# A change to a kernel

A Trainium2 kernel in raw Bass. Each change is traced through the code before it is run; then its result is given, and at the end why.

## The inputs

From the reference program:

~~~python
kernel_name = 'mk_rec_standalone_d1_rec_r8_981db7'
_drawn_inputs = setup_inputs
def setup_inputs(seed: int=0):
    np.random.seed(seed)
    _w = jnp.asarray
    def _rec_inputs():
        import jax
        import jax.numpy as jnp
        _rk = jax.random.key(seed)
        r_query = -9.80646e-05 + 1.00041 * jax.random.normal(jax.random.fold_in(_rk, 1), (2048, 128), jnp.float32)
        r_keys = -9.97791e-05 + 0.999858 * jax.random.normal(jax.random.fold_in(_rk, 2), (2048, 200, 128), jnp.float32)
        r_mask = jax.random.randint(jax.random.fold_in(_rk, 3), (2048, 200), 0, 2, jnp.int32)
        return (r_query, r_keys, r_mask)
    r_query, r_keys, r_mask = _rec_inputs()
    def _L0_rec_setup():
        import jax, jax.numpy as jnp
        import numpy as np
        EMBED_DIM = 128
        HIDDEN_DIM = 64
        BATCH = 512
        SEQ_LEN = 200
        NEG_INF = -1000000000.0
        key = jax.random.key(seed)
        ks = jax.random.split(key, 9)
        d, h = (EMBED_DIM, HIDDEN_DIM)
        query = jax.random.normal(ks[0], (BATCH, d), dtype=jnp.float32)
        keys = jax.random.normal(ks[1], (BATCH, SEQ_LEN, d), dtype=jnp.float32)
        mask = jax.random.randint(ks[2], (BATCH, SEQ_LEN), 0, 2, dtype=jnp.int32)
        s1 = 1.0 / np.sqrt(4 * d)
        s2 = 1.0 / np.sqrt(h)
        W1 = jax.random.uniform(ks[3], (4 * d, h), jnp.float32, -s1, s1)
        b1 = jax.random.uniform(ks[4], (h,), jnp.float32, -s1, s1)
        W2 = jax.random.uniform(ks[5], (h, h), jnp.float32, -s2, s2)
        b2 = jax.random.uniform(ks[6], (h,), jnp.float32, -s2, s2)
        W3 = jax.random.uniform(ks[7], (h, 1), jnp.float32, -s2, s2)
        b3 = jax.random.uniform(ks[8], (1,), jnp.float32, -s2, s2)
        return {'query': query, 'keys': keys, 'mask': mask, 'W1': W1, 'b1': b1, 'W2': W2, 'b2': b2, 'W3': W3, 'b3': b3}
    _L0_rec_all = _L0_rec_setup()
    _L0_rec_in = {k: v for k, v in _L0_rec_all.items() if k in ('W1', 'b1', 'W2', 'b2', 'W3', 'b3')}
    del _L0_rec_all
    return {'r_query': r_query, 'r_keys': r_keys, 'r_mask': r_mask, 'L0_rec_W1': _L0_rec_in['W1'], 'L0_rec_b1': _L0_rec_in['b1'], 'L0_rec_W2': _L0_rec_in['W2'], 'L0_rec_b2': _L0_rec_in['b2'], 'L0_rec_W3': _L0_rec_in['W3'], 'L0_rec_b3': _L0_rec_in['b3']}
def setup_inputs(seed=0):
    import zlib
    import numpy as np
    out = dict(_drawn_inputs(seed))
    spreads = {}
    factors = {'L0_rec_b1': 8.0, 'L0_rec_b2': 2.989}
    for name, (base, spread) in spreads.items():
        noise = np.random.default_rng([zlib.crc32(name.encode()), seed]).standard_normal(out[name].shape)
        drawn = base * np.exp(spread * noise) if base else spread * noise
        out[name] = jnp.asarray(drawn.astype(out[name].dtype))
    for name, factor in factors.items():
        out[name] = (out[name] * factor).astype(out[name].dtype)
    return out
~~~

## The kernel

This version passes the check below.

~~~python
from contextlib import ExitStack
import concourse.bass as bass
from concourse import mybir
from concourse.alu_op_type import AluOpType as ALU
F32 = mybir.dt.float32
F32R = mybir.dt.float32r
I32 = mybir.dt.int32
U8 = mybir.dt.uint8
ACT = mybir.ActivationFunctionType
AX = mybir.AxisListType
P = 128
NEG_INF = -1000000000.0
def din_attention(nc, query, keys, mask, w1, b1, w2, b2, w3, b3, out):
    B, S, D = keys.shape
    H = w2.shape[0]
    CB = 16
    TOK = CB * S
    J = TOK // P
    R = P // CB
    NCH = B // CB
    GC = 2
    NG = NCH // GC
    RING = 8
    GI = RING // GC
    ITERS = NCH // RING
    Q = 4
    QR = CB // Q
    PAIRS = QR // 2
    QT = QR * S // 2
    TSPLIT = [4, 4, 4, 4, 3, 3, 3]
    NT = len(TSPLIT)
    TSTART = [sum(TSPLIT[:t]) for t in range(NT)]
    CONV = len(TSPLIT)
    LAST = NCH + 6
    SUMS = [(5, 1, range(0, 8)), (6, 0, range(8, 16)), (6, 1, range(16, J))]
    assert D == P and R * J == S and sum(TSPLIT) == J and 2 * H == P
    keys_c = keys.rearrange("(n i) s d -> n (i s d)", i=CB).rearrange("n (p f) -> n p f", p=P)
    mask_g = mask.rearrange("(h g c q v) s -> h q c v g s", h=2, c=GC, q=Q, v=QR)
    out_g = out.rearrange("(g c i) d -> g c i d", c=GC, i=CB)
    with ExitStack() as ctx:
        def sb(name, shape, dt=F32):
            return ctx.enter_context(nc.sbuf_tensor(name, shape, dt))
        def ps(name):
            return ctx.enter_context(nc.psum_tensor(name, [P, 512], F32))
        def sem(name):
            return ctx.enter_context(nc.semaphore(name))
        ring = sb("ring", [P, RING, J * D])
        kt = sb("kt", [P, 2, J, P])
        we = sb("we", [P, 2, CB, H])
        h1 = sb("h1", [P, 2, QT])
        h1_hi = sb("h1_hi", [P, Q, QT], F32R)
        h1_lo = sb("h1_lo", [P, Q, QT], F32R)
        h2 = sb("h2", [P, 2, CB // 2, S])
        qt = sb("qt", [P, B])
        bias1 = sb("bias1", [P, B // 2])
        w1_sb = sb("w1_sb", [P, 4, H])
        w_key = sb("w_key", [P, H])
        w_query = sb("w_query", [P, H])
        w2_sb = sb("w2_sb", [P, P])
        w2_hi = sb("w2_hi", [P, P], F32R)
        w2_lo = sb("w2_lo", [P, P], F32R)
        w3_col = sb("w3_col", [P, 1])
        w3_sb = sb("w3_sb", [P, GC * PAIRS, 32])
        b1_sb = sb("b1_sb", [P, 1])
        b2_sb = sb("b2_sb", [P, 1])
        b3_sb = sb("b3_sb", [P, 1])
        ident = sb("ident", [P, P])
        own = sb("own", [P, CB])
        dropped = sb("dropped", [P, NG, S], U8)
        drop = sb("drop", [P, 2, S], U8)
        neg = sb("neg", [P, S])
        sc = sb("sc", [P, 2, S])
        pr = sb("pr", [P, 2, S])
        nmax = sb("nmax", [P, 2])
        rsum = sb("rsum", [P, 2])
        rinv = sb("rinv", [P, 2])
        pn = sb("pn", [P, 2, GC, J])
        pw = sb("pw", [P, 2, GC, J, CB])
        oh = sb("oh", [P, D])
        osb = sb("osb", [P, 2, D])
        q_nat = h2[:, :, :, :].rearrange("p a b s -> p (a b s)")[:, 0:B // P * D].rearrange(
            "p (n d) -> p n d", d=D)
        mstage = ring[:, RING - 4:RING, :].rearrange("p a f -> p (a f)").bitcast(I32)[:, :].rearrange(
            "p (g s) -> p g s", s=S)
        ps_t = [ps("ps_t0"), ps("ps_t1")]
        ps_1 = [ps("ps_10"), ps("ps_11")]
        ps_2 = [ps("ps_20"), ps("ps_21")]
        ps_s = ps("ps_s")
        ps_o = ps("ps_o")
        query_loaded = sem("query_loaded")
        weights_loaded = sem("weights_loaded")
        w2_cleared = sem("w2_cleared")
        stage_cleared = sem("stage_cleared")
        stage_cleared2 = sem("stage_cleared2")
        mask_loaded = sem("mask_loaded")
        mask_done = sem("mask_done")
        keys_loaded = [sem(f"keys_loaded{i}") for i in range(RING)]
        ident_ready = sem("ident_ready")
        consts = sem("consts")
        pool_chain = sem("pool_chain")
        w1_ready = sem("w1_ready")
        q_transposed = sem("q_transposed")
        q_copied = sem("q_copied")
        qw_done = sem("qw_done")
        bias1_ready = sem("bias1_ready")
        t_done = sem("t_done")
        kt_copied = sem("kt_copied")
        we_ready = sem("we_ready")
        we_mult = sem("we_mult")
        drop_ready = sem("drop_ready")
        l1_done = sem("l1_done")
        relu1_done = sem("relu1_done")
        hi_done = sem("hi_done")
        lo_done = sem("lo_done")
        l2_done = sem("l2_done")
        relu2_done = sem("relu2_done")
        l3_done = sem("l3_done")
        scores_copied = sem("scores_copied")
        masked = sem("masked")
        max_ready = sem("max_ready")
        exp_done = sem("exp_done")
        rinv_ready = sem("rinv_ready")
        probs_ready = sem("probs_ready")
        spread = [sem(f"spread{i}") for i in range(2)]
        pw_ready = sem("pw_ready")
        out_done = sem("out_done")
        half_copied = sem("half_copied")
        out_ready = sem("out_ready")
        stored = [sem(f"stored{i}") for i in range(2)]
        def wait(eng, s, it, per, const):
            v = it * per + const
            if not isinstance(v, int) or v > 0:
                eng.wait_ge(s, v)
        def steps(eng, body):
            for sl in range(RING):
                body(0, sl)
            with eng.Fori(1, ITERS) as it:
                for sl in range(RING):
                    body(it, sl)
            for sl in range(LAST - NCH):
                body(ITERS, sl)
        def real(it, off, n, per):
            return not isinstance(it, int) or 0 <= it * per + off < n
        block = ctx.enter_context(nc.Block())
        @block.sync
        def _(sp):
            sp.dma_start(q_nat, query.rearrange("(n p) d -> p n d", p=P)).then_inc(query_loaded, 16)
            sp.dma_start(w1_sb[:, :, :], w1.rearrange("(b d) h -> d b h", d=D)).then_inc(query_loaded, 16)
            def index(v):
                return v if isinstance(v, int) else sp.snap(v)
            def load(n, sl):
                sp.dma_start(ring[:, sl, :], keys_c[n]).then_inc(keys_loaded[sl], 16)
            load(0, 0)
            sp.wait_ge(weights_loaded, 16 * 9)
            for sl in range(1, RING - 4):
                load(sl, sl)
            sp.wait_ge(stage_cleared, 1)
            sp.wait_ge(stage_cleared2, 1)
            for half in range(2):
                for q in range(Q):
                    for c in range(GC):
                        p0 = 32 * q + QR * c
                        sp.dma_start(mstage[p0:p0 + QR, half * NG // 2:(half + 1) * NG // 2, :],
                                     mask_g[half, q, c]).then_inc(mask_loaded, 16)
            sp.wait_ge(mask_done, CONV)
            for sl in range(RING - 4, RING):
                load(sl, sl)
            def store(it, gl):
                par = gl % 2
                g = index(it * GI + gl)
                wait(sp, out_ready, it, GI, gl + 1)
                for c in range(GC):
                    sp.dma_start(out_g[g, c], osb[32 * c:32 * c + CB, par, :]).then_inc(stored[par], 16)
            def group(it, gl, first=False, loads=True):
                par = gl % 2
                wait(sp, probs_ready, it, GI, gl + 1)
                for q in range(Q):
                    for c in range(GC):
                        p0 = 32 * q + QR * c
                        sp.dma_start(pn[32 * q:32 * q + 32, par, c, :],
                                     pr[p0:p0 + QR, par, :].rearrange("v (r j) -> v r j", j=J)
                                     ).then_inc(spread[par], 16)
                if first:
                    return
                n = [it * RING + GC * gl + RING - GC + c for c in range(GC)]
                if loads:
                    n = [index(v) for v in n]
                wait(sp, out_done, it, GI, gl)
                for c in range(GC):
                    if loads:
                        load(n[c], (GC * gl + RING - GC + c) % RING)
                store(it, gl - 1)
            for gl in range(GI):
                group(0, gl, first=gl == 0)
            with sp.Fori(1, ITERS - 1) as it:
                for gl in range(GI):
                    group(it, gl)
            for gl in range(GI):
                group(ITERS - 1, gl, loads=gl == 0)
            store(ITERS - 1, GI - 1)
            for par in range(2):
                sp.wait_ge(stored[par], 16 * GC * NG // 2)
        @block.gpsimd
        def _(pool):
            nc.gpsimd.memset(ident[:, :], 0.0).then_inc(pool_chain, 1)
            nc.gpsimd.memset(own[:, :], 1.0).then_inc(pool_chain, 1)
            pool.wait_ge(pool_chain, 2)
            nc.gpsimd.affine_select(out=ident[:, :], in_=ident[:, :], compare_op=ALU.not_equal, fill=1.0,
                                    base=0, pattern=[[-1, P]], channel_multiplier=1).then_inc(ident_ready, 1)
            nc.gpsimd.memset(ring[:, RING - 2:RING, :].rearrange("p a f -> p (a f)"), 0.0).then_inc(stage_cleared2, 1)
            nc.gpsimd.affine_select(out=own[:, :], in_=own[:, :], compare_op=ALU.is_ge, fill=0.0,
                                    base=0, pattern=[[-R, CB]], channel_multiplier=1).then_inc(pool_chain, 1)
            pool.wait_ge(pool_chain, 3)
            nc.gpsimd.affine_select(out=own[:, :], in_=own[:, :], compare_op=ALU.is_ge, fill=0.0,
                                    base=R - 1, pattern=[[R, CB]], channel_multiplier=-1).then_inc(pool_chain, 1)
            pool.wait_ge(pool_chain, 4)
            pool.wait_ge(w1_ready, 2)
            pool.wait_ge(q_copied, 4)
            def weights(it, off):
                par = off % 2
                if isinstance(it, int):
                    qc = qt[:, (it * RING + off) * CB:(it * RING + off + 1) * CB]
                else:
                    qc = qt[:, bass.ds(it * (RING * CB) + off * CB, CB)]
                wait(pool, l1_done, it, RING * Q, Q * (off - 1))
                nc.gpsimd.tensor_tensor(we[:, par], w1_sb[:, 3:4, :].to_broadcast([P, CB, H]),
                                        qc.unsqueeze(2).to_broadcast([P, CB, H]), ALU.mult).then_inc(we_mult, 1)
                wait(pool, we_mult, it, RING, off + 1)
                nc.gpsimd.tensor_tensor(we[:, par], we[:, par], w_key[:, :].unsqueeze(1).to_broadcast([P, CB, H]),
                                        ALU.add).then_inc(we_ready, 1)
            def spread_probs(it, gl, par):
                wait(pool, spread[par], it, GI // 2 * 16 * Q * GC, (gl // 2 + 1) * 16 * Q * GC)
                wait(pool, out_done, it, GI, gl - 1)
                for c in range(GC):
                    ins = nc.gpsimd.tensor_tensor(pw[:, par, c], pn[:, par, c, :].unsqueeze(2).to_broadcast([P, J, CB]),
                                                  own[:, :].unsqueeze(1).to_broadcast([P, J, CB]), ALU.mult)
                ins.then_inc(pw_ready, 1)
            def take_mask(it, gl):
                if isinstance(it, int):
                    part = dropped[:, it * GI + gl, :]
                else:
                    part = dropped[:, bass.ds(it * GI + gl, 1), :].rearrange("p a s -> p (a s)")
                if isinstance(it, int) and it == 0 and gl == 0:
                    pool.wait_ge(mask_done, CONV)
                wait(pool, masked, it, GI, gl - 1)
                nc.gpsimd.tensor_copy(drop[:, gl % 2, :], part).then_inc(drop_ready, 1)
            def body(it, sl):
                if real(it, sl, NCH, RING):
                    weights(it, sl)
                gl = (sl - 3) // GC
                if sl % GC == 1 and real(it, gl, NG, GI):
                    take_mask(it, gl)
                gl = (sl - 4) // GC
                if sl % GC == 0 and real(it, gl, NG, GI):
                    spread_probs(it, gl, gl % 2)
            steps(pool, body)
        @block.scalar
        def _(act):
            act.wait_ge(w2_cleared, 1)
            act.dma_start(w2_sb[0:H, 0:H], w2).then_inc(weights_loaded, 16)
            act.dma_start(w2_sb[H:P, H:P], w2).then_inc(weights_loaded, 16)
            for half in range(2):
                p0 = half * H
                act.dma_start(w3_col[p0:p0 + H, :], w3).then_inc(weights_loaded, 16)
                act.dma_start(b1_sb[p0:p0 + H, :], b1.rearrange("(h a) -> h a", a=1)).then_inc(weights_loaded, 16)
                act.dma_start(b2_sb[p0:p0 + H, :], b2.rearrange("(h a) -> h a", a=1)).then_inc(weights_loaded, 16)
            act.dma_start(b3_sb[:, :], b3.rearrange("(h a) -> h a", a=1).to_broadcast([P, 1])).then_inc(weights_loaded, 16)
            act.wait_ge(weights_loaded, 16 * 9)
            for n in range(B // 2 // 512):
                act.wait_ge(qw_done, n + 1)
                nc.scalar.activation(bias1[:, 512 * n:512 * (n + 1)], ps_1[n % 2][:, :], ACT.Identity,
                                     bias=b1_sb[:, :]).then_inc(bias1_ready, 1)
            act.wait_ge(bias1_ready, B // 2 // 512)
            def relu1(it, m):
                wait(act, l1_done, it, RING * Q, m + 1)
                wait(act, lo_done, it, RING * Q, m - 1)
                for u in range(PAIRS):
                    if isinstance(it, int):
                        pair = (it * RING * Q + m) * PAIRS + u
                        bias = bias1[:, pair:pair + 1]
                    else:
                        bias = bias1[:, bass.ds(it * (RING * Q * PAIRS) + m * PAIRS + u, 1)]
                    ins = nc.scalar.activation(h1[:, m % 2, u * S:(u + 1) * S], ps_1[m % 2][:, u * S:(u + 1) * S],
                                               ACT.Relu, bias=bias)
                ins.then_inc(relu1_done, 1)
            def high_part(it, m):
                wait(act, relu1_done, it, RING * Q, m + 1)
                nc.scalar.activation(h1_hi[:, m % Q, :], h1[:, m % 2, :], ACT.Copy).then_inc(hi_done, 1)
            def relu2(it, m):
                wait(act, l2_done, it, RING * Q, m + 1)
                off = m // Q
                if m % Q == 0:
                    wait(act, l3_done, it, RING, off - 1)
                nc.scalar.activation(h2[:, off % 2, PAIRS * (m % Q):PAIRS * (m % Q + 1), :],
                                     ps_2[m % 2][:, 0:QT].rearrange("p (u s) -> p u s", s=S),
                                     ACT.Relu, bias=b2_sb[:, :]).then_inc(relu2_done, 1)
            def copy_scores(it, gl):
                wait(act, l3_done, it, RING, GC * (gl + 1))
                wait(act, exp_done, it, GI, gl - 1)
                nc.scalar.activation(sc[:, gl % 2, :].rearrange("p (r j) -> p r j", j=J),
                                     ps_s[:, 0:S].rearrange("p (j r) -> p r j", r=R),
                                     ACT.Identity, bias=b3_sb[:, :]).then_inc(scores_copied, 1)
            def exps(it, gl):
                par = gl % 2
                wait(act, max_ready, it, GI, gl + 1)
                wait(act, spread[par], it, GI // 2 * 16 * Q * GC, (gl // 2) * 16 * Q * GC)
                nc.scalar.activation(pr[:, par, :], sc[:, par, :], ACT.Exp, bias=nmax[:, par:par + 1],
                                     accum_out=rsum[:, par:par + 1]).then_inc(exp_done, 1)
            def copy_half(it, gl):
                wait(act, out_done, it, GI, gl + 1)
                wait(act, out_ready, it, GI, gl)
                nc.scalar.activation(oh[0:32 + CB, :], ps_o[64:96 + CB, 0:D], ACT.Copy).then_inc(half_copied, 1)
            def body(it, sl):
                for half in range(2):
                    m = Q * (sl - 1) + 2 * half
                    fresh = real(it, sl - 1, NCH, RING)
                    before = real(it, m - 2, NCH * Q, RING * Q)
                    softmax = sl % GC == 1 and half == 1 and real(it, (sl - 3) // GC, NG, GI)
                    if fresh:
                        relu1(it, m)
                        relu1(it, m + 1)
                    if sl % GC == 1 and half == 0 and real(it, (sl - 7) // GC, NG, GI):
                        copy_half(it, (sl - 7) // GC)
                    if fresh:
                        high_part(it, m)
                    if softmax:
                        copy_scores(it, (sl - 3) // GC)
                    if before:
                        relu2(it, m - 2)
                        relu2(it, m - 1)
                    if fresh:
                        high_part(it, m + 1)
                    if softmax:
                        exps(it, (sl - 3) // GC)
            steps(act, body)
        @block.tensor
        def _(pe):
            pe.wait_ge(ident_ready, 1)
            pe.wait_ge(query_loaded, 32)
            for n in range(B // P // 4):
                if n >= 2:
                    pe.wait_ge(q_copied, n - 1)
                for t in range(4):
                    mm = pe.transpose(ps_t[n % 2][:, t * P:(t + 1) * P], q_nat[:, 4 * n + t, :], ident[:, :])
                mm.then_inc(q_transposed, 1)
            pe.wait_ge(w1_ready, 2)
            pe.wait_ge(q_copied, B // P // 4)
            for n in range(B // 2 // 512):
                for half in range(2):
                    mm = pe.matmul(ps_1[n % 2][half * H:(half + 1) * H, :], w_query[:, :],
                                   qt[:, 1024 * n + half:1024 * (n + 1):2], start=True, stop=True)
                mm.then_inc(qw_done, 1)
            pe.wait_ge(bias1_ready, B // 2 // 512)
            pe.wait_ge(weights_loaded, 16 * 9)
            pe.wait_ge(consts, 3)
            def transposes(it, sl, t):
                n = NT * sl + t
                if t == 0:
                    pe.wait_ge(keys_loaded[sl], (it + 1) * 16)
                wait(pe, kt_copied, it, RING * NT, n - 1)
                for a in range(TSPLIT[t]):
                    j = TSTART[t] + a
                    mm = pe.transpose(ps_t[n % 2][:, a * P:(a + 1) * P], ring[:, sl, j * D:(j + 1) * D], ident[:, :])
                mm.then_inc(t_done, 1)
            def layer1(it, m):
                off = m // Q
                if m % Q == 0:
                    wait(pe, kt_copied, it, RING * NT, NT * (off + 1))
                    wait(pe, we_ready, it, RING, off + 1)
                wait(pe, relu1_done, it, RING * Q, m)
                for n in (m, m + 1):
                    for u in range(PAIRS):
                        for half in range(2):
                            i = QR * (n % Q) + 2 * u + half
                            mm = pe.matmul(ps_1[n % 2][half * H:(half + 1) * H, u * S:(u + 1) * S],
                                           we[:, off % 2, i, :], kt[:, off % 2, :, R * i:R * (i + 1)],
                                           start=True, stop=True)
                    mm.then_inc(l1_done, 1)
            def layer2(it, m, between):
                wait(pe, lo_done, it, RING * Q, m + 2)
                for k in (m, m + 1):
                    bank, n = ps_2[k % 2][:, 0:QT], k % Q
                    pe.matmul(bank, w2_hi[:, :], h1_hi[:, n, :], start=True, stop=False)
                    pe.matmul(bank, w2_hi[:, :], h1_lo[:, n, :], start=False, stop=False)
                    pe.matmul(bank, w2_lo[:, :], h1_hi[:, n, :], start=False, stop=True).then_inc(l2_done, 1)
                    if k == m:
                        between()
            def layer3(it, off):
                wait(pe, relu2_done, it, RING * Q, Q * (off + 1))
                c = off % GC
                if c == 0:
                    wait(pe, scores_copied, it, GI, off // GC)
                for u in range(PAIRS):
                    for q in range(Q):
                        mm = pe.matmul(ps_s[32 * q:32 * q + 32, 0:S], w3_sb[:, PAIRS * c + u, :],
                                       h2[:, off % 2, PAIRS * q + u, :],
                                       start=(c == 0 and u == 0), stop=(c == GC - 1 and u == PAIRS - 1))
                mm.then_inc(l3_done, 1)
            def weighted_sum(it, gl, js):
                par = gl % 2
                if js[0] == 0:
                    wait(pe, pw_ready, it, GI, gl + 1)
                    wait(pe, out_ready, it, GI, gl)
                for j in js:
                    for c in range(GC):
                        p0 = 64 * (j % 2) + 32 * c
                        slot = (GC * gl + c) % RING
                        mm = pe.matmul(ps_o[p0:p0 + CB, 0:D], pw[:, par, c, j, :], ring[:, slot, j * D:(j + 1) * D],
                                       start=(j < 2), stop=(j >= J - 2))
                if js[-1] == J - 1:
                    mm.then_inc(out_done, 1)
            def body(it, sl):
                for half in range(2):
                    m = Q * (sl - 1) + 2 * half
                    tiles = [0, 1, 2, 3] if half == 0 else [4, 5, 6]
                    def transpose_next():
                        if tiles and real(it, sl, NCH, RING):
                            transposes(it, sl, tiles.pop(0))
                    if half == 0:
                        transpose_next()
                    if real(it, sl - 1, NCH, RING):
                        layer1(it, m)
                    if half == 1:
                        transpose_next()
                    if half == 1 and real(it, sl - 2, NCH, RING):
                        layer3(it, sl - 2)
                    transpose_next()
                    if real(it, m - 2, NCH * Q, RING * Q):
                        layer2(it, m - 2, transpose_next)
                    else:
                        transpose_next()
                    for (step, h, js) in SUMS:
                        if half == h and sl % GC == step % GC and real(it, (sl - step) // GC, NG, GI):
                            weighted_sum(it, (sl - step) // GC, js)
                    transpose_next()
            steps(pe, body)
        @block.vector
        def _(dve):
            nc.vector.memset(w2_sb[:, :], 0.0).then_inc(w2_cleared, 1)
            nc.vector.memset(w3_sb[:, :, :], 0.0).then_inc(w1_ready, 1)
            nc.vector.memset(neg[:, :], NEG_INF)
            nc.vector.memset(ps_o[:, :], 0.0)
            nc.vector.memset(ring[:, RING - 4:RING - 2, :].rearrange("p a f -> p (a f)"), 0.0).then_inc(stage_cleared, 1)
            dve.wait_ge(query_loaded, 32)
            nc.vector.tensor_tensor(w_query[:, :], w1_sb[:, 0, :], w1_sb[:, 2, :], ALU.add)
            nc.vector.tensor_tensor(w_key[:, :], w1_sb[:, 1, :], w1_sb[:, 2, :], ALU.subtract).then_inc(w1_ready, 1)
            for n in range(B // P // 4):
                dve.wait_ge(q_transposed, n + 1)
                nc.vector.tensor_copy(qt[:, 512 * n:512 * (n + 1)], ps_t[n % 2][:, :]).then_inc(q_copied, 1)
            dve.wait_ge(weights_loaded, 16 * 9)
            dve.wait_ge(w1_ready, 1)
            for c in range(GC):
                for u in range(PAIRS):
                    for half in range(2):
                        col = QR * c + 2 * u + half
                        ins = nc.vector.tensor_copy(w3_sb[half * H:(half + 1) * H, PAIRS * c + u, col:col + 1],
                                                    w3_col[half * H:(half + 1) * H, :])
            ins.then_inc(consts, 1)
            nc.vector.tensor_copy(w2_hi[:, :], w2_sb[:, :]).then_inc(consts, 1)
            dve.wait_ge(consts, 2)
            nc.vector.tensor_tensor(w2_lo[:, :], w2_sb[:, :], w2_hi[:, :].bitcast(F32), ALU.subtract).then_inc(consts, 1)
            def convert_mask(n):
                part = slice(n * NG // CONV, (n + 1) * NG // CONV)
                dve.wait_ge(mask_loaded, 16 * 2 * Q * GC)
                nc.vector.tensor_scalar(dropped[:, part, :], mstage[:, part, :], 0, None, ALU.is_equal).then_inc(mask_done, 1)
            def copy_keys(it, sl, t):
                n = NT * sl + t
                wait(dve, t_done, it, RING * NT, n + 1)
                if t == 0:
                    wait(dve, l1_done, it, RING * Q, Q * (sl - 1))
                w = TSPLIT[t]
                nc.vector.tensor_copy(kt[:, sl % 2, TSTART[t]:TSTART[t] + w, :],
                                      ps_t[n % 2][:, 0:w * P].rearrange("p (a b) -> p a b", b=P)).then_inc(kt_copied, 1)
            def low_part(it, m):
                wait(dve, hi_done, it, RING * Q, m + 1)
                nc.vector.tensor_tensor(h1_lo[:, m % Q, :], h1[:, m % 2, :], h1_hi[:, m % Q, :].bitcast(F32),
                                        ALU.subtract).then_inc(lo_done, 1)
            def mask_and_max(it, gl):
                par = gl % 2
                nc.vector.copy_predicated(sc[:, par, :], drop[:, par, :], neg[:, :]).then_inc(masked, 1)
                wait(dve, masked, it, GI, gl + 1)
                nc.vector.tensor_reduce(nmax[:, par:par + 1], sc[:, par, :], AX.X, ALU.max, negate=True).then_inc(max_ready, 1)
            def normalize(it, gl):
                par = gl % 2
                wait(dve, exp_done, it, GI, gl + 1)
                nc.vector.reciprocal(rinv[:, par:par + 1], rsum[:, par:par + 1]).then_inc(rinv_ready, 1)
                wait(dve, rinv_ready, it, GI, gl + 1)
                nc.vector.tensor_scalar(pr[:, par, :], pr[:, par, :], rinv[:, par:par + 1], None,
                                        ALU.mult).then_inc(probs_ready, 1)
            def add_halves(it, gl):
                par = gl % 2
                wait(dve, half_copied, it, GI, gl + 1)
                wait(dve, stored[par], it, GI // 2 * 16 * GC, (gl // 2) * 16 * GC)
                nc.vector.tensor_tensor(osb[0:32 + CB, par, :], ps_o[0:32 + CB, 0:D], oh[0:32 + CB, :],
                                        ALU.add).then_inc(out_ready, 1)
            def body(it, sl):
                for t in range(NT):
                    new = real(it, sl, NCH, RING)
                    m = Q * (sl - 1) + (0 if t < 4 else 2)
                    softmax = sl % GC == 1 and real(it, (sl - 3) // GC, NG, GI)
                    if t == 6 and softmax:
                        wait(dve, scores_copied, it, GI, (sl - 3) // GC + 1)
                        wait(dve, drop_ready, it, GI, (sl - 3) // GC + 1)
                    if new:
                        copy_keys(it, sl, t)
                    if t == 6 and softmax:
                        mask_and_max(it, (sl - 3) // GC)
                    if t in (1, 2, 5, 6) and real(it, sl - 1, NCH, RING):
                        low_part(it, m + (t in (2, 6)))
                    if t == 0 and sl % GC == 0 and real(it, (sl - 4) // GC, NG, GI):
                        normalize(it, (sl - 4) // GC)
                    if t == 1 and sl % GC == 1 and real(it, (sl - 7) // GC, NG, GI):
                        add_halves(it, (sl - 7) // GC)
                    if isinstance(it, int) and it == 0 and sl == 2:
                        convert_mask(t)
            steps(dve, body)
_INS = ["r_query", "r_keys", "r_mask", "L0_rec_W1", "L0_rec_b1", "L0_rec_W2", "L0_rec_b2", "L0_rec_W3", "L0_rec_b3"]
def kernel(**inputs):
    import numpy as _np
    import concourse.bacc as _bacc
    from concourse import mybir as _mybir
    from concourse.bass_utils import run_bass_kernel_spmd as _run
    nc = _bacc.Bacc("TRN2", target_bir_lowering=False, num_devices=1)
    arrays, args = {}, []
    for name in _INS:
        a = _np.ascontiguousarray(inputs[name])
        arrays[f"in_{name}"] = a
        args.append(nc.dram_tensor(f"in_{name}", a.shape, _mybir.dt.from_np(a.dtype), kind="ExternalInput").ap())
    b, _, d = inputs["r_keys"].shape
    out = nc.dram_tensor("out_0", (b, d), _mybir.dt.float32, kind="ExternalOutput").ap()
    din_attention(nc, *args, out)
    r = _run(nc, [arrays], core_ids=[0])
    return r.results[0]["out_0"]
~~~

## The check

Each version is built for the chip and then run in the instruction-level simulator with its race detector on. The run must end, and the outputs must be finite and agree with the reference within bounds. A version can fail by a data race, a semaphore race, a deadlock, NaN or inf, wrong values, a read of memory that it has not written, or a refusal by the build. The simulator fills memory that was never written with NaN and refuses most reads of bytes that still belong to an earlier tile.

## Change 1, to the kernel above

~~~diff
--- before.py
+++ after.py
@@ -31,8 +31,13 @@
     NT = len(TSPLIT)
     TSTART = [sum(TSPLIT[:t]) for t in range(NT)]
     CONV = len(TSPLIT)
-    LAST = NCH + 6
-    SUMS = [(5, 1, range(0, 8)), (6, 0, range(8, 16)), (6, 1, range(16, J))]
+    LAST = NCH + 7
+    PE_SUMS = [(5, 1, range(0, 5)), (6, 0, range(5, 10)), (6, 1, range(10, 16))]
+    DVE_SUMS = [(5, 4), (6, 0), (6, 3), (6, 4), (6, 5)]
+    PE_SLOTS = PE_SUMS[-1][2][-1] + 1
+    POOL_SLOTS = 4
+    DVE_SLOTS = len(DVE_SUMS)
+    assert PE_SLOTS + POOL_SLOTS + DVE_SLOTS == J
     assert D == P and R * J == S and sum(TSPLIT) == J and 2 * H == P
     keys_c = keys.rearrange("(n i) s d -> n (i s d)", i=CB).rearrange("n (p f) -> n p f", p=P)
     mask_g = mask.rearrange("(h g c q v) s -> h q c v g s", h=2, c=GC, q=Q, v=QR)
@@ -75,7 +80,9 @@
         rsum = sb("rsum", [P, 2])
         rinv = sb("rinv", [P, 2])
         pn = sb("pn", [P, 2, GC, J])
-        pw = sb("pw", [P, 2, GC, J, CB])
+        pw = sb("pw", [P, 2, GC, PE_SLOTS, CB])
+        weighted = sb("weighted", [P, GC, POOL_SLOTS, D])
+        part_sum = sb("part_sum", [P, 2, GC, D])
         oh = sb("oh", [P, D])
         osb = sb("osb", [P, 2, D])
         q_nat = h2[:, :, :, :].rearrange("p a b s -> p (a b s)")[:, 0:B // P * D].rearrange(
@@ -123,6 +130,11 @@
         probs_ready = sem("probs_ready")
         spread = [sem(f"spread{i}") for i in range(2)]
         pw_ready = sem("pw_ready")
+        slots_summed = sem("slots_summed")
+        pool_weighted = sem("pool_weighted")
+        pool_halved = sem("pool_halved")
+        pool_added = sem("pool_added")
+        dve_added = sem("dve_added")
         out_done = sem("out_done")
         half_copied = sem("half_copied")
         out_ready = sem("out_ready")
@@ -185,7 +197,9 @@
                 n = [it * RING + GC * gl + RING - GC + c for c in range(GC)]
                 if loads:
                     n = [index(v) for v in n]
-                wait(sp, out_done, it, GI, gl)
+                    wait(sp, pool_added, it, GI, gl)
+                    wait(sp, dve_added, it, GI * GC * DVE_SLOTS, gl * GC * DVE_SLOTS)
+                    wait(sp, slots_summed, it, GI, gl)
                 for c in range(GC):
                     if loads:
                         load(n[c], (GC * gl + RING - GC + c) % RING)
@@ -232,9 +246,25 @@
                 wait(pool, spread[par], it, GI // 2 * 16 * Q * GC, (gl // 2 + 1) * 16 * Q * GC)
                 wait(pool, out_done, it, GI, gl - 1)
                 for c in range(GC):
-                    ins = nc.gpsimd.tensor_tensor(pw[:, par, c], pn[:, par, c, :].unsqueeze(2).to_broadcast([P, J, CB]),
-                                                  own[:, :].unsqueeze(1).to_broadcast([P, J, CB]), ALU.mult)
+                    ins = nc.gpsimd.tensor_tensor(pw[:, par, c],
+                                                  pn[:, par, c, 0:PE_SLOTS].unsqueeze(2).to_broadcast([P, PE_SLOTS, CB]),
+                                                  own[:, :].unsqueeze(1).to_broadcast([P, PE_SLOTS, CB]), ALU.mult)
                 ins.then_inc(pw_ready, 1)
+            def add_slots(it, gl):
+                par, js = gl % 2, slice(PE_SLOTS, PE_SLOTS + POOL_SLOTS)
+                slot = GC * gl % RING
+                keys_j = ring[:, slot:slot + GC, js.start * D:js.stop * D].rearrange("p c (j d) -> p c j d", d=D)
+                nc.gpsimd.tensor_tensor(weighted[:, :, :, :], keys_j,
+                                        pn[:, par, :, js].unsqueeze(3).to_broadcast([P, GC, POOL_SLOTS, D]),
+                                        ALU.mult).then_inc(pool_weighted, 1)
+                wait(pool, pool_weighted, it, GI, gl + 1)
+                half = POOL_SLOTS // 2
+                nc.gpsimd.tensor_tensor(weighted[:, :, 0:half, :], weighted[:, :, 0:half, :],
+                                        weighted[:, :, half:, :], ALU.add).then_inc(pool_halved, 1)
+                wait(pool, pool_halved, it, GI, gl + 1)
+                wait(pool, out_done, it, GI, gl - 1)
+                nc.gpsimd.tensor_tensor(part_sum[:, par], weighted[:, :, 0, :], weighted[:, :, 1, :],
+                                        ALU.add).then_inc(pool_added, 1)
             def take_mask(it, gl):
                 if isinstance(it, int):
                     part = dropped[:, it * GI + gl, :]
@@ -253,6 +283,7 @@
                 gl = (sl - 4) // GC
                 if sl % GC == 0 and real(it, gl, NG, GI):
                     spread_probs(it, gl, gl % 2)
+                    add_slots(it, gl)
             steps(pool, body)
         @block.scalar
         def _(act):
@@ -309,7 +340,8 @@
             def copy_half(it, gl):
                 wait(act, out_done, it, GI, gl + 1)
                 wait(act, out_ready, it, GI, gl)
-                nc.scalar.activation(oh[0:32 + CB, :], ps_o[64:96 + CB, 0:D], ACT.Copy).then_inc(half_copied, 1)
+                par = gl % 2
+                nc.scalar.activation(oh[0:32 + CB, :], ps_o[64:96 + CB, par * D:(par + 1) * D], ACT.Copy).then_inc(half_copied, 1)
             def body(it, sl):
                 for half in range(2):
                     m = Q * (sl - 1) + 2 * half
@@ -319,7 +351,7 @@
                     if fresh:
                         relu1(it, m)
                         relu1(it, m + 1)
-                    if sl % GC == 1 and half == 0 and real(it, (sl - 7) // GC, NG, GI):
+                    if sl % GC == 1 and half == 1 and real(it, (sl - 7) // GC, NG, GI):
                         copy_half(it, (sl - 7) // GC)
                     if fresh:
                         high_part(it, m)
@@ -400,15 +432,22 @@
                 par = gl % 2
                 if js[0] == 0:
                     wait(pe, pw_ready, it, GI, gl + 1)
-                    wait(pe, out_ready, it, GI, gl)
+                    wait(pe, out_ready, it, GI, gl - 1)
                 for j in js:
                     for c in range(GC):
                         p0 = 64 * (j % 2) + 32 * c
                         slot = (GC * gl + c) % RING
-                        mm = pe.matmul(ps_o[p0:p0 + CB, 0:D], pw[:, par, c, j, :], ring[:, slot, j * D:(j + 1) * D],
-                                       start=(j < 2), stop=(j >= J - 2))
-                if js[-1] == J - 1:
-                    mm.then_inc(out_done, 1)
+                        mm = pe.matmul(ps_o[p0:p0 + CB, par * D:(par + 1) * D], pw[:, par, c, j, :],
+                                       ring[:, slot, j * D:(j + 1) * D], start=(j < 2), stop=(j == PE_SLOTS - 1))
+                if js[-1] == PE_SLOTS - 1:
+                    mm.then_inc(slots_summed, 1)
+            def add_partitions(it, gl):
+                par = gl % 2
+                wait(pe, dve_added, it, GI * GC * DVE_SLOTS, (gl + 1) * GC * DVE_SLOTS)
+                for c in range(GC):
+                    mm = pe.matmul(ps_o[32 * c:32 * c + CB, par * D:(par + 1) * D], own[:, :], part_sum[:, par, c, :],
+                                   start=False, stop=True)
+                mm.then_inc(out_done, 1)
             def body(it, sl):
                 for half in range(2):
                     m = Q * (sl - 1) + 2 * half
@@ -429,7 +468,9 @@
                         layer2(it, m - 2, transpose_next)
                     else:
                         transpose_next()
-                    for (step, h, js) in SUMS:
+                    if half == 0 and sl % GC == 1 and real(it, (sl - 7) // GC, NG, GI):
+                        add_partitions(it, (sl - 7) // GC)
+                    for (step, h, js) in PE_SUMS:
                         if half == h and sl % GC == step % GC and real(it, (sl - step) // GC, NG, GI):
                             weighted_sum(it, (sl - step) // GC, js)
                     transpose_next()
@@ -491,8 +532,19 @@
                 par = gl % 2
                 wait(dve, half_copied, it, GI, gl + 1)
                 wait(dve, stored[par], it, GI // 2 * 16 * GC, (gl // 2) * 16 * GC)
-                nc.vector.tensor_tensor(osb[0:32 + CB, par, :], ps_o[0:32 + CB, 0:D], oh[0:32 + CB, :],
+                nc.vector.tensor_tensor(osb[0:32 + CB, par, :], ps_o[0:32 + CB, par * D:(par + 1) * D], oh[0:32 + CB, :],
                                         ALU.add).then_inc(out_ready, 1)
+            def add_slot(it, gl, n):
+                par, j = gl % 2, J - DVE_SLOTS + n
+                if n == 0:
+                    wait(dve, pool_added, it, GI, gl + 1)
+                for c in range(GC):
+                    if n > 0:
+                        wait(dve, dve_added, it, GI * GC * DVE_SLOTS, GC * (gl * DVE_SLOTS + n - 1) + c + 1)
+                    nc.vector.scalar_tensor_tensor(
+                        out=part_sum[:, par, c, :], in0=ring[:, (GC * gl + c) % RING, j * D:(j + 1) * D],
+                        scalar=pn[:, par, c, j:j + 1], in1=part_sum[:, par, c, :],
+                        op0=ALU.mult, op1=ALU.add).then_inc(dve_added, 1)
             def body(it, sl):
                 for t in range(NT):
                     new = real(it, sl, NCH, RING)
@@ -509,8 +561,11 @@
                         low_part(it, m + (t in (2, 6)))
                     if t == 0 and sl % GC == 0 and real(it, (sl - 4) // GC, NG, GI):
                         normalize(it, (sl - 4) // GC)
-                    if t == 1 and sl % GC == 1 and real(it, (sl - 7) // GC, NG, GI):
-                        add_halves(it, (sl - 7) // GC)
+                    if t == 1 and sl % GC == 0 and real(it, (sl - 8) // GC, NG, GI):
+                        add_halves(it, (sl - 8) // GC)
+                    for n, (step, place) in enumerate(DVE_SUMS):
+                        if t == place and sl % GC == step % GC and real(it, (sl - step) // GC, NG, GI):
+                            add_slot(it, (sl - step) // GC, n)
                     if isinstance(it, int) and it == 0 and sl == 2:
                         convert_mask(t)
             steps(dve, body)
~~~

### Trace

1. Hunks in order.
 - Constants: LAST becomes NCH+7. The 25 slots split into PE 0..15, Pool 16..19 and DVE 20..24.
 - Buffers: `pw` shrinks to 16 slots; `weighted` and `part_sum` are new.
 - Five new semaphores.
 - SP: the load guard becomes `pool_added`, `dve_added`, `slots_summed`, under `if loads`.
 - Pool: `spread_probs` is shortened and `add_slots` is added.
 - ACT: `copy_half` reads columns `par * D` of `ps_o` and moves to half 1.
 - PE: `weighted_sum` writes `ps_o` columns `par * D`, waits `out_ready` at gl-1, and increments `slots_summed`; `add_partitions` increments `out_done`.
 - DVE: `add_halves` moves to sl-8; `add_slot` is added.

2. Trip counts. NCH=128, RING=8, ITERS=16, NG=64, GI=4. The epilogue runs sl 0..6. Group 63 needs DVE step 2*63+8=134, which is 16*8+6, the last one. `add_partitions(63)` falls at 133 (sl=5). At sl=0 inside the loop, `(sl-8)//2` is -4, giving waits `half_copied >= 4it-3` and `stored >= 64it-64`; group 4it-4 has 2it-2 predecessors of its parity at 32 each, so the counts agree.

3. Space in bytes per partition. ring 102400, kt 25600, we 8192, h1 3200, h1_hi and h1_lo 12800, h2 12800, qt 8192, bias1 4096: 177280. w1_sb 1024, w_key and w_query 512, three w2 tensors 1536, w3_sb 512, four small columns 16, ident 512, own 64: 181456. dropped 12800, drop 400, neg 800, sc and pr 3200, three pairs 24, pn 400: 199080. pw 4096, weighted 4096, part_sum 2048, oh 512, osb 1024: 210856. Against about 208 KiB there are about 2,000 bytes left, enough for padding of the small tensors.

4. Ring reuse. Group gl loads into the slots of gl-1. `wait(sp, pool_added, it, GI, gl)`, `dve_added >= 40it+10gl` and `slots_summed >= 4it+gl` cover all three readers of groups through gl-1. The earlier transposes sit before `slots_summed` on PE. Are the keys visible to Pool? The chain is keys_loaded, PE, t_done, DVE, probs_ready, SP, spread, Pool. That holds.

5. `pn` reuse when `loads` is false (groups 61..63). Spread 62 overwrites the parity of group 60. `store(60)` in `group(61)` first waits out_ready 61, which follows out_done 61 and hence every read of group 60. Spread 63 follows `store(61)` in the same way, and spread 61 follows the waits of group 60. No hole there.

6. `part_sum`. Pool writes parity g after `wait(pool, out_done, it, GI, gl - 1)`, so g-2 has been consumed. DVE n=0 waits `pool_added >= g+1`. For n>0 the value is 10g+2(n-1)+c+1, exactly the earlier add on the same c. PE waits 10(g+1). `weighted` is reduced with a wait between each dependent pair. `own` reaches PE through `pw_ready`.

7. Operands. Pool's product has three free dims [2,4,128] in SBUF, and the DVE in0 and in1 both start at partition 0 with a [P,1] scalar. The `own` matmul writes 16 rows at partition 0 or 32. These are acceptable; Pool touches no PSUM.

8. Accumulation bits. The Trainium skill's PSUM page says a first matmul clears bits over the whole bank and written quadrants, columns of the other parity included. Does group g+1 clear g's bits before `add_partitions(g)` with start=False? On PE, `add_partitions(g)` is at sl=2g+7 half 0, and `weighted_sum(g+1, 0..4)` with `start=(j < 2)` is at sl=2g+7 half 1. Program order puts the addition first; the clear leaves data in place. The values are right.

9. Deadlock. `add_partitions(g)` at step 2g+7 half 0 needs DVE step 2g+6 t=5, which needs transposes and layer1 of step 2g+6 only. DVE n=0 at 2g+5 t=4 needs Pool step 2g+4. Pool needs spread(g), which SP issues after `store(g-2)`, ready at DVE step 2g+4 t=1. ACT `copy_half(g)` at 2g+7 half 1 needs out_ready from DVE 2g+6 t=1. Every edge points backwards, so no cycle.

10. `ps_o` between engines. Both parities lie in one tensor of [P,512] fp32, i.e. one 2 KiB bank: columns 0..127 and 128..255. The old wait `out_ready, it, GI, gl` let group g start only after all groups through g-1 had been read out. The new `gl - 1` releases it once g-2 is out. Take g=0: ACT `copy_half(0)` at sl=7 half 1 reads `ps_o[64:112, 0:128]` after out_done 1. PE at sl=7 half 1 issues `weighted_sum(1, 0..4)`, which writes `ps_o[64:80]` and `[96:112]`, columns 128..255, on odd j. Bytes are disjoint; bank and quadrants 2 and 3 are the same.

11. Does another wait order them? PE in sl=7 half 1 (m=26) waits `relu1_done >= 26`, which ACT reached in half 0; layer3(5) waits `relu2_done >= 24`, half 0; layer2(24) waits `lo_done >= 26`, whose last high part, 25, is also half 0. `pw_ready >= 2` comes from Pool, and none of Pool's waits before it covers `copy_half(0)`. `out_ready >= 0` is empty. ACT issues `copy_half(0)` in half 1, after those. In the other direction, everything ACT waited for before `copy_half(0)`, out_done 1 included, is given before these matmuls. Nothing orders the pair.

12. The DVE side is the same. `add_halves(0)` at sl=8, t=1 reads `ps_o[0:48, 0:128]` (quadrants 0 and 1). PE at sl=7 half 1 and sl=8 half 0 writes group 1 at partitions 0 and 32 of that bank. PE's layer2 in sl=8 half 0 waits `lo_done >= 28`, all from DVE step 7. No edge covers it. The PSUM page states that a TensorE write with a ScalarE or VectorE read on one bank and quadrant collides even at disjoint columns.

13. Weighing. Bytes, counts, space and cycles come out clean. The one fault is the relaxed `out_ready` wait with both parities in one bank: the missing order exists on every schedule and recurs for each group from the first. If the detector looked only at bytes, the version would get through, as the columns do not overlap. The forecast is a PSUM bank conflict on `ps_o`, first between `copy_half(0)` and `weighted_sum(1)`.

Verdict before the run: it fails with a data race (chance of passing: 27 in 100).

### Result

The version failed with a data race.

~~~text
PsumBankConflict: PSUM bank conflict (core 0): PE WRITE(ps_o) and the earlier Activation READ(ps_o) both use PSUM bank 7, partitions 64-95, and nothing orders them: the earlier instruction is Activation instruction #122 and engine PE is only synchronized with Activation instructions through #117.
Prior Instruction I-907 : ACT Activation wait:S[out_done]>=1 out=[dt.float32@oh_set:[[128, 48], [1, 128]]] in=[dt.float32@ps_o_set+32768:[[512, 48], [1, 128]], 0, 1, 0] func=ActivationFunctionType.Copy  update:S[half_copied]++1
Current Instruction I-2390 :  PE Matmult out=[dt.float32@ps_o_set+32896:[[512, 16], [1, 128]]] in=[dt.float32@ring_set+6528:[[25600, 128], [1, 128]], dt.float32@pw_set+528:[[1024, 128], [1, 16]]] start_tensor_calc=True stop_tensor_calc=False tile_size=(128, 32) tile_position=(0, 64) 
~~~

## Trying a fix

Steps 10 and 11 found this: instruction #122 is `copy_half` reading `ps_o` partitions 64-111 after `out_done` 1, and I-2390 is the `weighted_sum(1)` matmul at column 128 of bank 7. Restoring `out_ready` at `gl` also requires `add_halves` to move ahead of that wait.

~~~diff
--- before.py
+++ after.py
@@ -433,5 +433,5 @@
                 if js[0] == 0:
                     wait(pe, pw_ready, it, GI, gl + 1)
-                    wait(pe, out_ready, it, GI, gl - 1)
+                    wait(pe, out_ready, it, GI, gl)
                 for j in js:
                     for c in range(GC):
@@ -562,6 +562,6 @@
                     if t == 0 and sl % GC == 0 and real(it, (sl - 4) // GC, NG, GI):
                         normalize(it, (sl - 4) // GC)
-                    if t == 1 and sl % GC == 0 and real(it, (sl - 8) // GC, NG, GI):
-                        add_halves(it, (sl - 8) // GC)
+                    if t == 3 and sl % GC == 1 and real(it, (sl - 7) // GC, NG, GI):
+                        add_halves(it, (sl - 7) // GC)
                     for n, (step, place) in enumerate(DVE_SUMS):
                         if t == place and sl % GC == step % GC and real(it, (sl - step) // GC, NG, GI):
~~~

`out_ready` g+1 follows both reads of group g, so the next group's matmuls are ordered after them. The new risk is a cycle. At step 2g+7, `add_halves` at t=3 needs `copy_half` in half 1, which needs that half's `layer1`; PE issues it, and transposes 0 to 3, before the restored wait. No edge points forward. Space and counts stay put; a hidden second fault is the remaining doubt. Chance of passing: 88 in 100.

The patched version passed the check.

The run confirms that the restored wait orders PE after both readers of `ps_o` and that `add_halves` at `sl - 7`, t=3, closes no cycle; it was not run on a chip. This cures the fault. It gives up overlapping one group's readout with the next group's first matmuls. Both column halves remain but buy no overlap, and `LAST = NCH + 7` leaves a final step empty; `NCH + 6` would do.

## Why change 1 failed

The Trainium skill's PSUM page gives the rule: two engines need an order whenever they share a bank and a 32-partition quadrant, even at different columns. Before the change, `wait(pe, out_ready, it, GI, gl)` supplied it. `add_halves` increments `out_ready` after waiting for `half_copied`, so one wait covered both readers.

A run on the chip can go wrong as well. The page reports the collision error and mostly wrong read data for a TensorE write overlapping a ScalarE read, disjoint columns included.

The trace in hindsight. Steps 10 and 11 decided it, and their thresholds recount correctly, as does the space total of step 3.

Step 12 is false in part. It counts PE's writes at sl=7 half 1 as unordered against `add_halves(0)`. DVE reaches that read at sl=8, t=1 only after `copy_keys` has waited `t_done >= 57` and `>= 58`. Those counts come from transposes that PE issues in step 8, after the matmuls of sl=7 half 1, so these writes are ordered before the read. The writes at sl=8 half 0 are left without an order: the last DVE count that PE waits for before them is `kt_copied >= 57`, given at t=0, before `add_halves(0)`.

The result settles the doubt in step 13: between two engines in PSUM the detector works by bank and quadrant, whether or not the bytes overlap. The second pair, in step 12, stands in the code but was not reported. The patched version lacks it too, because PE waits for `out_ready` through the previous group.

Step 9 says that DVE step 2g+6 at t=5 needs only transposes and `layer1` of that step. That is too narrow. `low_part` at t=5 waits for ACT's first high part of half 1, and ACT reaches it only after the `relu2` calls of half 0, which wait for PE's `layer2` of half 0. PE issues that work before `add_partitions(g)`, so the step's conclusion stands.

That conclusion holds for the relaxed wait alone. With the wait restored and `add_halves` still at `sl - 8`, PE at step 2g+7 half 1 would wait for DVE step 2g+8, whose `copy_keys` waits for transposes that PE issues later. Both edits of the fix are therefore needed together.

To carry over. When a PSUM tile is double-buffered by columns and the wait on its readout is relaxed by one group, check whether both halves lie in one bank and quadrant. If they do, every ScalarE and VectorE read of one half still needs an order against TensorE's writes to the other. Before restoring such a wait, check that the readout is placed where it can finish without work that the waiting engine issues later.
